# A change to a kernel

A Trainium2 kernel in raw Bass. Each change is traced through the code before it is run; then its result is given, and at the end why.

## The inputs

The reference program's inputs, by name, type and shape:

~~~text
L0_attn_hidden_states: float32 [2, 1024, 256]
L0_attn_Wq: float32 [2048, 256]
L0_attn_Wk: float32 [2048, 256]
L0_attn_Wv: float32 [2048, 256]
L0_attn_conv_q: float32 [2048, 4]
L0_attn_conv_k: float32 [2048, 4]
L0_attn_conv_v: float32 [2048, 4]
L0_attn_A_log: float32 [16]
L0_attn_dt_bias: float32 [2048]
L0_attn_Wsv: float32 [128, 128]
L0_attn_Wb1: float32 [32, 3]
L0_attn_bb1: float32 [32]
L0_attn_Wb2: float32 [1, 32]
L0_attn_bb2: float32 [1]
L0_attn_Wa1: float32 [32, 3]
L0_attn_ba1: float32 [32]
L0_attn_Wa2: float32 [1, 32]
L0_attn_ba2: float32 [1]
L0_attn_Wg1: float32 [128, 256]
L0_attn_Wg2: float32 [2048, 128]
L0_attn_bg2: float32 [2048]
L0_attn_norm_w: float32 [128]
L0_attn_Wo: float32 [256, 2048]
L0_ffn_w1: float32 [704, 256]
L0_ffn_w2: float32 [704, 256]
L0_ffn_w3: float32 [256, 704]
L1_attn_Wq: float32 [2048, 256]
L1_attn_Wk: float32 [512, 256]
L1_attn_Wv: float32 [512, 256]
L1_attn_Wo: float32 [256, 2048]
L1_attn_bo: float32 [256]
L1_ffn_w_gate_up: float32 [2048, 256]
L1_ffn_w_down: float32 [256, 1024]
L2_attn_wq: float32 [256, 256]
L2_attn_bq: float32 [256]
L2_attn_wk: float32 [256, 32]
L2_attn_bk: float32 [32]
L2_attn_wv: float32 [256, 32]
L2_attn_bv: float32 [32]
L2_attn_wo: float32 [256, 256]
L2_attn_bo: float32 [256]
L2_ffn_gate_weight: float32 [16, 256]
L2_ffn_fc_up_blocks_scale: float32 [16, 16, 128]
L2_ffn_fc_up_global_scale: float32 [1]
L2_ffn_fc_down_blocks_scale: float32 [16, 8, 256]
L2_ffn_fc_down_global_scale: float32 [1]
L2_ffn_fc_up_qweights: int32 [16, 256, 128]
L2_ffn_fc_down_qweights: int32 [16, 128, 256]
L3_attn_qkv_w: float32 [6144, 256]
L3_attn_out_w: float32 [256, 2048]
L3_attn_gate_w: float32 [2048, 256]
L3_attn_norm_w: float32 [2048]
L3_ffn_router_w: float32 [8, 256]
L3_ffn_w_gate: float32 [8, 256, 176]
L3_ffn_w_up: float32 [8, 256, 176]
L3_ffn_w_down: float32 [8, 176, 256]
L3_ffn_sw_gate: float32 [256, 704]
L3_ffn_sw_up: float32 [256, 704]
L3_ffn_sw_down: float32 [704, 256]
L3_ffn_shared_gate_w: float32 [256]
~~~

## The kernel

This version passes the check below. Parts that the changes do not touch are left out, as marked.

~~~python
from contextlib import ExitStack
import numpy as np
import concourse.bass as bass
from concourse import mybir
ALU = mybir.AluOpType
ACT = mybir.ActivationFunctionType
F32 = mybir.dt.float32
I32 = mybir.dt.int32
AX = mybir.AxisListType.X
ds = bass.ds
P = 128
B, S, D = 2, 1024, 256
NT = B * S // P
KD = D // P
GRP = 512
NG = B * S // GRP
class Resident:
    pass
class Chain:
    def __init__(self, eng, sem, base):
        self.eng, self.sem, self.base, self.n, self.at = eng, sem, base, 0, {}
    def did(self, instruction, *step):
        instruction.then_inc(self.sem, 1)
        self.n += 1
        self.at[step] = self.n
        return self.n
    def after(self, *step):
        self.need(self.at[step])
    def need(self, step):
        self.eng.wait_ge(self.sem, self.base + step)
    def link(self, instruction):
        self.need(self.did(instruction))
def bc(ap, axis, n):
    v = ap.unsqueeze(axis)
    shape = list(v.shape)
    shape[axis] = n
    return v.to_broadcast(shape)
# ... lines 38 to 47 left out
def load_and_norm(nc, T, ins):
    with ExitStack() as c:
        sb = lambda n, s: c.enter_context(nc.sbuf_tensor("n0" + n, s, F32))
# ... lines 51 to 60 left out
        with nc.Block() as block:
# ... lines 62 to 68 left out
            def _(dve):
# ... lines 70 to 75 left out
                def normalise(g):
                    dve.wait_ge(squared, C * (g + 1))
                    nc.vector.tensor_scalar(var[:, g], var[:, g], 1.0 / D, 1e-5, ALU.mult, ALU.add).then_inc(var_ready, 1)
                    dve.wait_ge(rstd_ready, g + 1)
                    nc.vector.tensor_tensor(group(xn, g), group(xn, g), bc(rstd[:, g], 2, D), ALU.mult).then_inc(xn_ready, 1)
# ... lines 81 to 126 left out
BW = 1 << BL
# ... lines 128 to 137 left out
def delta_attention(nc, T, ins):
    with ExitStack() as c:
        sb = lambda n, s: c.enter_context(nc.sbuf_tensor("d_" + n, s, F32))
# ... lines 141 to 148 left out
        half = sb("half", [P, 1])
# ... lines 150 to 167 left out
        tot = sb("tot", [P, 2, 2 * GRP])
# ... lines 169 to 183 left out
        act_steps, pool_steps, dve_steps = sem("act_steps"), sem("pool_steps"), sem("dve_steps")
# ... lines 185 to 216 left out
        band = lambda r: slice(r * BW, (r + 1) * BW)
# ... lines 218 to 221 left out
        tok = lambda u: ((u % 2) * 2 + (u // 2) % 2) * GRP
# ... lines 223 to 233 left out
        with nc.Block() as block:
# ... lines 235 to 251 left out
            def _(pe):
# ... lines 253 to 257 left out
                def products(u, lv):
                    h = 1 << lv
                    if lv < BL:
                        out = lpd[:, 0:P].rearrange("p (x c m h) -> p x c m h", x=2, c=NC, h=h)
                        moving = kq[:, u % 2].rearrange("p x (c r m two h) -> p x c r m two h", c=NC, r=NB, two=2, h=h)
                        for k in range(NC):
                            for r in range(NB):
                                last = nc.tensor.matmul(out[band(r), :, k], kF[:, u % 2, blk(k, r)], moving[:, :, k, r, :, 1], start=True, stop=True,
                                                        tile_position=(0, BW * r), skip_group_check=True)
# ... lines 267 to 272 left out
                def in_blocks(at_col, left, right, blocks, shift_in, shift_out):
                    for k in range(NC):
                        for r in blocks:
                            i, o = band(r + shift_in), band(r + shift_out)
                            last = nc.tensor.matmul(xy[o, at_col + k * BW:at_col + (k + 1) * BW], left(i, k, r), right(i, k, r), start=True, stop=True,
                                                    tile_position=(i.start, o.start), skip_group_check=True)
# ... lines 279 to 284 left out
                for t in range(TURNS):
# ... lines 286 to 292 left out
                    if (u := unit(t, 3)) is not None:
# ... lines 294 to 296 left out
                        for j in range(8):
                            r, e = j % 4, j // 4
                            last = nc.tensor.matmul(fr[32 * r:32 * r + 32, 3, :], pick[:, e], sqs[:, j] if j < 7 else osq[:], start=(e == 0), stop=(e == 1),
                                                    tile_position=(0, 32 * r), skip_group_check=True)
# ... lines 301 to 1021 left out
def feed_forward(nc, T, name, NTL, kind, w, gates=None, pieces=None, prepare=None, raw=None, ternary=False, out=None, norms=NG):
# ... lines 1023 to 1026 left out
    with ExitStack() as c:
        sb = lambda n, s: c.enter_context(nc.sbuf_tensor(name + n, s, F32))
# ... lines 1029 to 1037 left out
        pg, py = psum("pg", [P, 2, parts, GRP]), psum("py", [P, 2, GRP])
# ... lines 1039 to 1056 left out
        with nc.Block() as block:
# ... lines 1058 to 1155 left out
            def _(dve):
# ... lines 1157 to 1175 left out
                def normalise(g):
                    dve.wait_ge(rstd_ready, g + 1)
                    nc.vector.tensor_tensor(xn[:], xn[:], bc(rstd[:], 2, D), ALU.mult).then_inc(xn_ready, 1)
# ... lines 1179 to 1217 left out
QT = S // P
RISE = [7, 0, 6, 1, 5, 2, 4, 3]
def causal_attention(nc, T, ins):
    with ExitStack() as c:
        sb = lambda n, s: c.enter_context(nc.sbuf_tensor("c_" + n, s, F32))
        sem = stage_semaphores(nc, c, "c_")
        wqo, wkv = sb("wqo", [P, 3, 2 * D]), sb("wkv", [P, 2, 2 * D])
        mask, bias = sb("mask", [P, P]), sb("bias", [P, D])
        kT, vt = sb("kT", [P, 2, S]), sb("vt", [P, 2, QT, P])
        qT = sb("qT", [P, 2, S])
        nmax, rsum, rinv = sb("nmax", [P, 4]), sb("rsum", [P, 4]), sb("rinv", [P, 4])
        pr, pT = sb("pr", [P, 2, S]), sb("pT", [P, 2, S])
        oT = sb("oT", [P, 2, P])
# ... lines 1231 to 1233 left out
        sc, tp, po, py = psum("sc", [P, 2, 2, GRP]), psum("tp", [P, 2, GRP]), psum("po", [P, GRP]), psum("py", [P, GRP])
# ... lines 1235 to 1237 left out
        sc_mm, diag, maxed, expd, rec = sem("sc_mm"), sem("diag"), sem("maxed"), sem("expd"), sem("rec")
# ... lines 1239 to 1241 left out
        LAST = slice((NG - 1) * GRP, NG * GRP)
        HEADS, GROUPS = B * H1, B * KV1
        STEPS = HEADS * QT
# ... lines 1245 to 1267 left out
        with nc.Block() as block:
# ... lines 1269 to 1285 left out
            def _(pe):
# ... lines 1287 to 1290 left out
                def keys(s, g):
# ... lines 1292 to 1303 left out
                def queries(h, g):
                    pe.wait_ge(head_loaded[h % 3], 16 * (h // 3) + 16)
                    k, x0 = bank(query_at[h, g]), batch(h) * S + g * GRP
                    for kd in range(KD):
                        last = nc.tensor.matmul(tp[:, k, :], wqo[:, h % 3, kd * P:(kd + 1) * P], T.xnT[:, kd, x0:x0 + GRP], start=(kd == 0), stop=(kd == KD - 1))
                    last.then_inc(tp_mm, 1)
# ... lines 1310 to 1365 left out
            def _(act):
                def arrived(use):
                    act.wait_ge(tp_mm, use + 1)
                    return use % 2
                def keys(s, g):
                    if s >= 2:
                        act.wait_ge(sc_mm, 4 * QT * (s - 1))
                    k = arrived(key_at[s, g])
                    nc.scalar.activation(kT[:, s % 2, g * GRP:(g + 1) * GRP], tp[:, k, :], ACT.Copy).then_inc(tp_read, 1)
                def values(s, g):
                    if s >= 2:
                        act.wait_ge(o_mm, 4 * QT * (s - 1))
                    k = arrived(value_at[s, g])
                    nc.scalar.activation(vt[:, s % 2, 4 * g:4 * g + 4].rearrange("p t d -> p (t d)"), tp[:, k, :], ACT.Copy).then_inc(tp_read, 1)
                def queries(h, g):
                    if h >= 2:
                        act.wait_ge(sc_mm, QT * (h - 1))
                    k = arrived(query_at[h, g])
                    nc.scalar.activation(qT[:, h % 2, g * GRP:(g + 1) * GRP], tp[:, k, :], ACT.Copy).then_inc(tp_read, 1)
                def probs(n):
                    w = (tile(n) + 1) * P
                    act.wait_ge(maxed, n + 1)
# ... lines 1388 to 1393 left out
                def heads_out(n):
# ... lines 1395 to 1397 left out
                    nc.scalar.activation(oT[:, n % 2], po[:, 0:P], ACT.Copy).then_inc(o_ready, 1)
# ... lines 1399 to 1407 left out
                for kd, into in enumerate((po, py)):
                    act.wait_ge(turned, kd + 1)
                    nc.scalar.activation(T.xnT[:, kd, LAST], into[:], ACT.Copy).then_inc(copied, 1)
                for n in range(STEPS):
# ... lines 1412 to 1414 left out
                    for k in range(chunks(n)):
# ... lines 1416 to 1419 left out
                        nc.scalar.activation(pT[:, n % 2, k * GRP:k * GRP + w], tp[:, b, 0:w], ACT.Copy).then_inc(tp_read, 1)
# ... lines 1421 to 1431 left out
            def _(pool):
# ... lines 1433 to 1436 left out
                nc.gpsimd.tensor_tensor(T.x[:], T.x[:], bc(bias[:], 1, NT), ALU.add).then_inc(biased, 1)
            @block.vector
            def _(dve):
# ... lines 1440 to 1443 left out
                nc.vector.tensor_tensor(xn[:], xt, bc(mean[:], 2, D), ALU.subtract).then_inc(centred, 1)
# ... lines 1445 to 1448 left out
                nc.vector.tensor_tensor(xn[:], xn[:], bc(rstd[:], 2, D), ALU.mult).then_inc(xn_ready, 1)
                dve.wait_ge(consts, 32)
                def row_max(n):
# ... lines 1452 to 1458 left out
                    nc.vector.tensor_reduce(nmax[:, n % 4:n % 4 + 1], sc[:, n % 2].rearrange("p k n -> p (k n)")[:, 0:(t + 1) * P], AX, ALU.max, negate=True).then_inc(maxed, 1)
# ... lines 1460 to 1479 left out
def store_gates(sp, gates, turned_rows, stored):
    by_band = gates.rearrange("(b q a i) -> q b a i", q=32, a=4, i=32)
    for a in range(4):
        sp.dma_start(by_band[:, :, a], turned_rows[32 * a:32 * a + 32, :].rearrange("q (b i) -> q b i", i=32)).then_inc(stored, 16)
    sp.wait_ge(stored, 64)
def two_best(nc, ch, E, p, rest, key, sel, both, top, tot, order, weights, floor, parts=(0, 1, 2, 3)):
    TTS = lambda o, a, b, op: ch.link(nc.vector.tensor_tensor(o, a, b, op))
    def pick():
        ch.link(nc.vector.tensor_reduce(top[:], rest[:], AX, ALU.max))
        TTS(key[:], rest[:], bc(top[:], 2, E), ALU.is_equal)
        TTS(key[:], key[:], bc(order[:, 16 - E:16], 1, NT), ALU.mult)
        ch.link(nc.vector.tensor_reduce(top[:], key[:], AX, ALU.max))
        TTS(sel[:], key[:], bc(top[:], 2, E), ALU.is_equal)
    if 0 in parts:
        ch.link(nc.vector.tensor_reduce(tot[:], p[:], AX, ALU.add))
        ch.link(nc.vector.reciprocal(tot[:], tot[:]))
        TTS(p[:], p[:], bc(tot[:], 2, E), ALU.mult)
        ch.link(nc.vector.tensor_copy(rest[:], p[:]))
    if 1 in parts:
        pick()
        ch.link(nc.vector.tensor_copy(both[:], sel[:]))
        ch.link(nc.vector.tensor_scalar(sel[:], sel[:], 2.0, None, ALU.mult))
        TTS(rest[:], rest[:], sel[:], ALU.subtract)
    if 2 in parts:
        pick()
        TTS(both[:], both[:], sel[:], ALU.add)
    if 3 in parts:
        TTS(p[:], p[:], both[:], ALU.mult)
        ch.link(nc.vector.tensor_reduce(tot[:], p[:], AX, ALU.add))
        if floor:
            ch.link(nc.vector.tensor_scalar(tot[:], tot[:], floor, None, ALU.add))
        ch.link(nc.vector.reciprocal(tot[:], tot[:]))
        TTS(weights, p[:], bc(tot[:], 2, E), ALU.mult)
H2, G2, D2 = 16, 2, 16
PAD = 32
ONE = 16.0
def rotary_attention(nc, T, ins):
    with ExitStack() as c:
        sb = lambda n, s: c.enter_context(nc.sbuf_tensor("r_" + n, s, F32))
        sem = stage_semaphores(nc, c, "r_")
        W = D + 2 * G2 * D2
        NR = H2 + G2
        wqkv, bqkv = sb("wqkv", [P, KD, W]), sb("bqkv", [P, W])
        wo, bo = sb("wo", [P, KD, D]), sb("bo", [P, D])
        cos, sin = sb("cos", [P, QT, D2]), sb("sin", [P, QT, D2])
        lin = sb("lin", [P, 4, W])
        rc, rs = sb("rc", [P, 4, NR, D2]), sb("rs", [P, 4, NR, D2])
# ... lines 1527 to 1533 stand in the diff
        rows, turned_rows = sb("rows", [P, E2, NT]), sb("turned_rows", [P, E2 * NT])
        rows_turned, rows_stored = sem("rows_turned"), sem("rows_stored")
        pT = sb("pT", [P, 3, 4, GRP])
        oT = sb("oT", [P, 2, 4, GRP])
        otok, rinv, oall = sb("otok", [P, 2, H2, PAD]), sb("rinv", [P, 2, H2]), sb("oall", [P, 2, D])
        oallT, ys = sb("oallT", [P, 2, KD, P]), sb("ys", [P, 2, D])
        ps = c.enter_context(nc.psum_tensor("r_ps", [P, 7, GRP], F32))
        out_ps = c.enter_context(nc.psum_tensor("r_out", [P, GRP], F32))
        loaded, late_loaded, zeroed, made, biased, v_ready = sem("loaded"), sem("late_loaded"), sem("zeroed"), sem("made"), sem("biased"), sem("v_ready")
        rows_mm, rows_read = sem("rows_mm"), sem("rows_read")
        cols_mm, cols_read = sem("cols_mm"), sem("cols_read")
        rc_ready, rs_ready, qp_ready, kp_ready = sem("rc"), sem("rs"), sem("qp"), sem("kp")
        maxed, av_mm, evacuated = sem("maxed"), sem("av_mm"), sem("evac")
        inverted, scaled, added = sem("inverted"), sem("scaled"), sem("added")
        logits_mm, logits_ready, softplus_ready, less_max, exp_ready = (sem("logits_mm"), sem("logits_ready"), sem("softplus"), sem("less_max"),
# ... lines 1549 to 1594 stand in the diff
                for dst, name in ((wqkv, "w2qkv"), (bqkv, "b2qkv"), (sin, "sin"), (cos, "cos")):
                    sp.dma_start(dst[:], ins[name]).then_inc(loaded, 16)
                for dst, name in ((wo, "w2o"), (bo, "b2o"), (gw, "gate2"), (order, "order")):
                    sp.dma_start(dst[:], ins[name]).then_inc(late_loaded, 16)
                sp.wait_ge(rows_turned, 1)
                store_gates(sp, T.gates2, turned_rows, rows_stored)
            @block.gpsimd
            def _(pool):
                nc.gpsimd.memset(qp[:, 0:4], 0.0).then_inc(zeroed, 1)
                pool.wait_ge(zeroed, 1)
                pool.wait_ge(loaded, 64)
                for t in range(NT):
                    if t < 12:
                        nc.gpsimd.memset(qp[:, t + 4], 0.0).then_inc(zeroed, 1)
                    pool.wait_ge(rows_read, t + 1)
                    lq = lin[:, t % 4, 0:NR * D2].rearrange("p (h d) -> p h d", d=D2)
# ... lines 1611 to 1613 left out
                    nc.gpsimd.tensor_tensor(rs[:, t % 4, :, 0:8], lq[:, :, 8:16], sin[:, t % QT:t % QT + 1, 0:8].to_broadcast([P, NR, D2 // 2]), ALU.mult).then_inc(rs_ready, 1)
                    pool.wait_ge(rs_ready, t + 1)
                    pool.wait_ge(rc_ready, t + 1)
                    nc.gpsimd.tensor_tensor(qp[:, t, :, 0:D2], rc[:, t % 4, 0:H2], rs[:, t % 4, 0:H2], ALU.add).then_inc(qp_ready, 1)
                pool.wait_ge(late_loaded, 64)
                nc.gpsimd.tensor_tensor(T.x[:], T.x[:], bc(bo[:], 1, NT), ALU.add).then_inc(biased, 1)
                pool.wait_ge(biased, 1)
                for t in range(NT):
                    pool.wait_ge(cols_read, y_slot[t] + 1)
                    nc.gpsimd.tensor_tensor(T.x[:, t, :], T.x[:, t, :], ys[:, t % 2, :], ALU.add).then_inc(added, 1)
                pool.wait_ge(added, NT)
            @block.tensor
            def _(pe):
                row, col = 0, 0
                pe.wait_ge(loaded, 64)
                def into_cols():
                    nonlocal col
                    if col_before[col] is not None:
                        pe.wait_ge(cols_read, col_before[col] + 1)
                    col += 1
                    return col_bank[col - 1]
                def into_rows():
                    nonlocal row
                    if row_before(row) is not None:
                        pe.wait_ge(rows_read, row_before(row) + 1)
                    row += 1
                    return row_pair(row - 1)
                def heads_transposed(t):
                    k = into_cols()
# ... lines 1643 to 1648 stand in the diff
                        last = nc.tensor.transpose(ps[:, k, g * P:(g + 1) * P], kp[:, t % 4, g].rearrange("p h d -> p (h d)"), T.ident[:])
                    last.then_inc(cols_mm, 1)
                for t in range(NT + 2):
                    if t < NT:
                        r = into_rows()
                        for kd in range(KD):
                            last = nc.tensor.matmul(ps[:, r, 0:W], T.xnT[:, kd, tok(t)], wqkv[:, kd], start=(kd == 0), stop=(kd == KD - 1))
                        last.then_inc(rows_mm, 1)
                    if t >= 2:
                        pe.wait_ge(qp_ready, t - 1)
                        heads_transposed(t - 2)
                        pe.wait_ge(kp_ready, t - 1)
# ... lines 1661 to 1675 stand in the diff
                def finish(t, part):
                    if part == 0:
                        pe.wait_ge(evacuated, 4 * (t // 4) + 4)
                        k = into_cols()
                        for j in range(4):
                            last = nc.tensor.transpose(ps[:, k, j * P:(j + 1) * P], oT[:, (t // 4) % 2, j, (t % 4) * P:(t % 4 + 1) * P], T.ident[:])
                        last.then_inc(cols_mm, 1)
                    elif part == 1:
                        pe.wait_ge(scaled, t + 1)
                        k = into_cols()
                        for kd in range(KD):
                            last = nc.tensor.transpose(ps[:, k, kd * P:(kd + 1) * P], oall[:, t % 2, kd * P:(kd + 1) * P], T.ident[:])
                        last.then_inc(cols_mm, 1)
                    else:
                        pe.wait_ge(cols_read, oT_slot[t] + 1)
                        k = into_cols()
# ... lines 1692 to 1740 stand in the diff
                    finish(t, 1)
                for t in range(12, 16):
                    finish(t, 2)
            @block.scalar
            def _(act):
                col = 0
                def from_cols():
                    nonlocal col
                    act.wait_ge(cols_mm, col + 1)
                    col += 1
                    return col_bank[col - 1]
                def queries(t):
                    k = from_cols()
                    nc.scalar.activation(qT[:, :, tok(t)], ps[:, k, :].rearrange("p (j i) -> p j i", j=4), ACT.Copy, scale=1.0 / D2).then_inc(cols_read, 1)
                def values(t):
                    act.wait_ge(rows_read, t + 1)
                    if t == 0:
                        act.wait_ge(made, 4)
                    nc.scalar.activation(v1[:, t, :, 0:D2], lin[:, t % 4, NR * D2:W].rearrange("p (g d) -> p g d", g=G2), ACT.Copy).then_inc(v_ready, 1)
                values(0)
                values(1)
                for t in range(NT):
                    if t + 2 < NT:
                        values(t + 2)
# ... lines 1765 to 1775 stand in the diff
                        if t >= 2:
                            act.wait_ge(scaled, t - 1)
                        nc.scalar.activation(otok[:, t % 2].rearrange("p h d -> p (h d)"), ps[:, k, :], ACT.Copy).then_inc(cols_read, 1)
                    elif part == 1:
                        if t >= 2:
                            act.wait_ge(cols_mm, y_slot[t - 2] + 1)
                        nc.scalar.activation(oallT[:, t % 2].rearrange("p k i -> p (k i)"), ps[:, k, 0:D], ACT.Copy).then_inc(cols_read, 1)
                    else:
# ... lines 1784 to 1818 stand in the diff
                    finish(t, 1)
                for t in range(12, 16):
                    finish(t, 2)
            @block.vector
            def _(dve):
                row = 0
                nc.vector.memset(kp[:], 0.0).then_inc(made, 1)
                nc.vector.memset(v1[:], 0.0).then_inc(made, 1)
                dve.wait_ge(made, 2)
                nc.vector.memset(kp[:, :, :, :, D2:D2 + 1], ONE).then_inc(made, 1)
                nc.vector.memset(v1[:, :, :, D2:D2 + 1], 1.0).then_inc(made, 1)
                dve.wait_ge(loaded, 64)
                dve.wait_ge(made, 4)
                def keys(t):
                    dve.wait_ge(rs_ready, t + 1)
                    dve.wait_ge(rc_ready, t + 1)
                    if t >= 4:
                        dve.wait_ge(cols_mm, 2 * (t - 4) + 2)
                    nc.vector.tensor_tensor(kp[:, t % 4, :, :, 0:D2], bc(rc[:, t % 4, H2:NR], 2, 4), bc(rs[:, t % 4, H2:NR], 2, 4), ALU.add).then_inc(kp_ready, 1)
                for t in range(NT):
                    dve.wait_ge(rows_mm, t + 1)
# ... lines 1840 to 1843 left out
                    nc.vector.tensor_tensor(lin[:, t % 4], ps[:, row_pair(t), 0:W], bqkv[:], ALU.add).then_inc(rows_read, 1)
                    dve.wait_ge(rows_read, t + 1)
                    nc.vector.tensor_tensor(rs[:, t % 4, :, 8:16], lin[:, t % 4, 0:NR * D2].rearrange("p (h d) -> p h d", d=D2)[:, :, 0:8],
                                            sin[:, t % QT:t % QT + 1, 8:16].to_broadcast([P, NR, D2 // 2]), ALU.mult)
                    nc.vector.tensor_tensor(rc[:, t % 4], lin[:, t % 4, 0:NR * D2].rearrange("p (h d) -> p h d", d=D2),
                                            cos[:, t % QT:t % QT + 1, :].to_broadcast([P, NR, D2]), ALU.mult).then_inc(rc_ready, 1)
                    if t:
                        keys(t - 1)
                keys(NT - 1)
                row = NT
                ch = Chain(dve, dve_steps, 0)
                def normalise(t):
                    dve.wait_ge(cols_read, o_slot[t] + 1)
                    if t >= 2:
                        dve.wait_ge(cols_mm, oT_slot[t - 2] + 1)
# ... lines 1859 to 1892 stand in the diff
NU3 = H3 // 2
E_Q, E_K, E_G, E_V, E_O, E_DEC, E_QD, E_KD, E_CD, E_NW, E_END = 0, 256, 512, 768, 1024, 1280, 1536, 1664, 1792, 1793, 1794
def decay_attention(nc, T, ins):
    with ExitStack() as c:
        sb = lambda n, s: c.enter_context(nc.sbuf_tensor("e_" + n, s, F32))
        sem = stage_semaphores(nc, c, "e_")
        wts = sb("wts", [P, 3, E_END])
        qkT, gT = sb("qkT", [P, 2, 2, GRP]), sb("gT", [P, 2, GRP])
        qdT, v = sb("qdT", [P, 2, GRP]), sb("v", [P, 2, 4, P])
        kvd, at = sb("kvd", [P, 2, 4, P]), sb("at", [P, 2, 2, 4, P])
        mid = sb("mid", [P, 2, 3, P])
        carry = sb("carry", [P, 2, NU3, P])
        osq, og = sb("osq", [P, 2, GRP]), sb("og", [P, 2, GRP])
        o = sb("o", [P, 2, GRP])
        acc = sb("acc", [P, 2, GRP])
        ms, rms = sb("ms", [P, 4]), sb("rms", [P, 4])
        gw, order = sb("gw", [P, KD, E3 + 1]), sb("order", [P, E2])
        lg, e1, p, key, sel, both = [sb(n, [P, NT, E3]) for n in ("lg", "e1", "p", "key", "sel", "both")]
        top, tot, zs = sb("top", [P, NT]), sb("tot", [P, NT]), sb("zs", [P, NT])
        rows, turned_rows = sb("rows", [P, E3 + 2, NT]), sb("turned_rows", [P, (E3 + 2) * NT])
        rows_turned, rows_stored = sem("rows_turned"), sem("rows_stored")
# ... lines 1914 to 1916 left out
        py = c.enter_context(nc.psum_tensor("e_py", [P, 2, GRP], F32))
# ... lines 1918 to 1923 left out
        gate_loaded, logits_ready, exp_ready, shared_ready, dve_steps = sem("gate_loaded"), sem("logits"), sem("exp"), sem("shared"), sem("dve_steps")
# ... lines 1925 to 1927 left out
        NGR = B * S // GRP
        N = NGR * NU3
# ... lines 1930 to 1933 left out
        with nc.Block() as block:
            @block.sync
            def _(sp):
                for n in range(N):
# ... lines 1938 to 1940 left out
                    if n == 2:
                        sp.dma_start(gw[:], ins["gate3"]).then_inc(gate_loaded, 16)
                        sp.dma_start(order[:], ins["order"]).then_inc(gate_loaded, 16)
                    if n == N - 2:
                        sp.wait_ge(rows_turned, 1)
                        store_gates(sp, T.gates3, turned_rows, rows_stored)
            @block.tensor
            def _(pe):
                slot = 0
                def into_mid():
                    nonlocal slot
                    if slot >= 3:
                        pe.wait_ge(md_read, slot - 2)
                    slot += 1
                    return (slot - 1) % 3
                for n in range(N + 2):
# ... lines 1957 to 2009 left out
                    if 0 <= u < N:
# ... lines 2011 to 2016 left out
                        for k in range(4):
                            for a in range(2):
                                last = nc.tensor.matmul(po[hf(a), tk(k)], v[:, u % 2, k, hf(a)], at[:, u % 2, a, k, :], start=(k == 0), stop=(first and k == 0),
                                                        tile_position=(0, a * D3), skip_group_check=True)
                        for k in range(1 if first else 0, 4):
                            for a in range(2):
                                s_k = mid[hf(a), u % 2, k - 1, hf(a)] if k else carry[hf(a), gu % 2, hu, hf(a)]
                                last = nc.tensor.matmul(po[hf(a), tk(k)], s_k, qdT[hf(a), u % 2, tk(k)], start=False, stop=True,
                                                        tile_position=(a * D3, a * D3), skip_group_check=True)
# ... lines 2026 to 2034 left out
            def _(act):
                for n in range(N + 1):
                    if n < N:
# ... lines 2038 to 2045 left out
                        nc.scalar.activation(gT[:, n % 2, :], pj[:, 0, :], ACT.Tanh, scale=0.5).then_inc(pj_read, 1)
# ... lines 2047 to 2179 left out
        sb = lambda n, s: c.enter_context(nc.sbuf_tensor(n, s, F32))
        T = Resident()
        T.x, T.xnT = sb("x_res", [P, NT, D]), sb("xnT", [P, KD, B * S])
        T.ident, T.ones, T.mhalf = sb("ident", [P, P]), sb("ones", [P, P]), sb("mhalf", [P, 1])
        T.ins = ins
        T.ternary = sb("ternary", [P, 3])
        T.gates2 = nc.dram_tensor("gates2", (E2 * B * S,), F32, kind="Internal").ap()
        T.gates3 = nc.dram_tensor("gates3", ((E3 + 2) * B * S,), F32, kind="Internal").ap()
        T.out = out
        early = c.enter_context(ExitStack())
        T.f0w, T.f0sums = [early.enter_context(nc.sbuf_tensor(n, s, F32)) for n, s in (("f0w", [P, F0, 3 * D]), ("f0sums", [P, F0 + 1, 3]))]
# ... lines 2191 to 2197 left out
E2, E3 = 16, 8
# ... lines 2199 to 2237 left out
def layout(v):
# ... lines 2239 to 2271 left out
    heads = lambda w, n: transposed(w).reshape(P, KD, n, P).transpose(2, 0, 1, 3).reshape(n, P, D)
# ... lines 2273 to 2308 left out
    both = lambda experts, shared: np.concatenate([l3f(experts).transpose(0, 2, 1).reshape(-1, D), l3f(shared).T])
# ... lines 2310 to 2323 left out
~~~

## The check

Each version is built for the chip and then run in the instruction-level simulator with its race detector on. The run must end, and the outputs must be finite and agree with the reference within bounds. A version can fail by a data race, a semaphore race, a deadlock, NaN or inf, wrong values, a read of memory that it has not written, or a refusal by the build. The simulator fills memory that was never written with NaN and refuses most reads of bytes that still belong to an earlier tile.

## Change 1, to the kernel above

~~~diff
--- before.py
+++ after.py
@@ -1527,7 +1527,7 @@
         qp, kp = sb("qp", [P, NT, H2, PAD]), sb("kp", [P, 4, G2, 4, PAD])
         qT, kT = sb("qT", [P, 4, B * S]), sb("kT", [P, G2, B * S])
         v1 = sb("v1", [P, NT, G2, PAD])
-        nm = sb("nm", [P, 2, 2, H2])
+        nm = sb("nm", [P, 2, 2, 4])
         gw, order = sb("gw", [P, KD, E2]), sb("order", [P, E2])
         lg, e1, p, key, sel, both = [sb(n, [P, NT, E2]) for n in ("lg", "e1", "p", "key", "sel", "both")]
         top, tot = sb("top", [P, NT]), sb("tot", [P, NT])
@@ -1549,46 +1549,48 @@
                                                                         sem("exp_ready"))
         act_steps, dve_steps = sem("act_steps"), sem("dve_steps")
         band = lambda i: slice(i * PAD, (i + 1) * PAD)
-        NP1 = 4 * QT * 2
-        STEPS = 64
         tok = lambda t: slice(t * P, (t + 1) * P)
-        FIRST_ROWS = NT + STEPS
+        SETS = B * S // GRP * 4
+        ROWS = 16 * SETS
+        LATE = 20
+        LAST = ROWS + LATE
+        TURNED, FREED = 18, ROWS + 2
         col_bank, col_before = [], []
         def add_cols(bank):
             before = max([u for u, k in enumerate(col_bank) if k == bank], default=None)
             col_bank.append(bank)
             col_before.append(before)
-        def row_pair(use):
-            if NT <= use < FIRST_ROWS:
-                return 2 * ((use - NT) % 3)
-            return 2 * (use % 2)
-        def row_before(use):
-            return max((u for u in range(use) if row_pair(u) == row_pair(use)), default=None)
-        exp_slot, o_slot, oT_slot, y_slot = {}, {}, {}, {}
-        slot = 2 * NT
-        last_group = None
-        for G in range(5):
-            if G == 4:
-                last_group = slot
-            for s in range(STEPS):
-                if G:
-                    if s % 2 == 0:
-                        exp_slot[32 * (G - 1) + s // 2] = slot
-                    slot += 2
-                slot += G < 4 and s >= 16 and s % 16 == 5
-                if G >= 2 and s % 16 in (1, 7, 13):
-                    (o_slot, oT_slot, y_slot)[(s % 16) // 6][4 * (G - 2) + s // 16] = slot
-                    slot += 1
-            slot += G < 4
+        row_pair = lambda use: 2 * (use % 2)
+        row_before = lambda use: use - 2 if use >= 2 else None
+        turns_set = lambda x: (x - TURNED) // 16 if x >= TURNED and (x - TURNED) % 16 == 0 and x < TURNED + ROWS else None
+        parts_at = {6: 0, 11: 1, 15: 2}
+        def finishes(y):
+            if y >= 64 and y % 16 in parts_at:
+                return 4 * (y // 64 - 1) + y % 64 // 16, parts_at[y % 16]
+            return None
+        exp_slot, q_slot, o_slot, oT_slot, y_slot = {}, {}, {}, {}, {}
+        for use in range(2 * NT):
+            add_cols(4 + use % 3)
+        for x in range(LAST):
+            y = x - LATE
+            free = 4 if x < FREED else 0
+            bank_for = lambda: free + len(col_bank) % (7 - free)
+            if y >= 0:
+                if y % 2 == 0:
+                    exp_slot[y // 2] = len(col_bank)
+                add_cols(bank_for())
+                add_cols(bank_for())
+            if turns_set(x) is not None:
+                q_slot[turns_set(x)] = len(col_bank)
+                add_cols(bank_for())
+            if finishes(y) is not None:
+                t, part = finishes(y)
+                (o_slot, oT_slot, y_slot)[part][t] = len(col_bank)
+                add_cols(bank_for())
         for part in range(3):
             for t in range(12, 16):
-                (o_slot, oT_slot, y_slot)[part][t] = slot
-                slot += 1
-        for use in range(slot):
-            if use >= last_group:
-                add_cols((use - last_group) % 6)
-            else:
-                add_cols(6 if 2 * NT <= use < 2 * NT + 4 else 4 + use % 3)
+                (o_slot, oT_slot, y_slot)[part][t] = len(col_bank)
+                add_cols(len(col_bank) % 7)
         with nc.Block() as block:
             @block.sync
             def _(sp):
@@ -1643,6 +1645,13 @@
                     for j in range(4):
                         last = nc.tensor.transpose(ps[:, k, j * P:(j + 1) * P], qp[:, t, 4 * j:4 * j + 4].rearrange("p h d -> p (h d)"), T.ident[:])
                     last.then_inc(cols_mm, 1)
+                def set_transposed(w):
+                    pe.wait_ge(maxed, 4 * w + 4)
+                    k = into_cols()
+                    for i in range(4):
+                        heads = qp[:, w // 4 * 4 + i, w % 4 * 4:w % 4 * 4 + 4].rearrange("p h d -> p (h d)")
+                        last = nc.tensor.transpose(ps[:, k, i * P:(i + 1) * P], heads, T.ident[:])
+                    last.then_inc(cols_mm, 1)
                 def keys_transposed(t):
                     k = into_cols()
                     for g in range(G2):
@@ -1661,15 +1670,15 @@
                         keys_transposed(t - 2)
                 pe.wait_ge(cols_read, 2 * NT)
                 pe.wait_ge(late_loaded, 64)
-                def outputs(G, n, h, last=1):
-                    N, j, kt, b = 32 * G + n, n // 8, n % 8, G // 2
+                def outputs(N, h, last=1):
+                    w, kt = N // 8, N % 8
                     x = slice(h * 2 * P, (last + 1) * 2 * P)
                     if h == 0:
                         pe.wait_ge(cols_read, exp_slot[N] + 4)
-                        if kt == 0 and (G or j):
-                            pe.wait_ge(evacuated, 4 * G + j)
+                        if kt == 0 and w:
+                            pe.wait_ge(evacuated, w)
                     for i in range(4):
-                        product = nc.tensor.matmul(out_ps[band(i), x], v1[:, b * QT + kt, j // 2, :], pT[:, N % 3, i, x],
+                        product = nc.tensor.matmul(out_ps[band(i), x], v1[:, w // 8 * QT + kt, w % 4 // 2, :], pT[:, N % 3, i, x],
                                                 start=(kt == 0 and h == 0), stop=(kt == 7 and last == 1), tile_position=(0, i * PAD))
                     if last:
                         product.then_inc(av_mm, 1)
@@ -1692,49 +1701,42 @@
                         for kd in range(KD):
                             last = nc.tensor.matmul(ps[:, k, 0:D], oallT[:, t % 2, kd], wo[:, kd], start=(kd == 0), stop=(kd == KD - 1))
                         last.then_inc(cols_mm, 1)
-                for G in range(5):
-                    for s in range(STEPS):
-                        if G < 4:
-                            t, j, half, i0 = 4 * G + s // 16, (s % 16) // 4, (s // 2) % 2, 2 - 2 * (s % 2)
-                            r = into_rows()
-                        for w in range(2):
-                            if G < 4:
-                                keys = slice((t // QT) * S + half * GRP, (t // QT) * S + (half + 1) * GRP)
-                                last = nc.tensor.matmul(ps[:, r + w, :], qT[band(i0 + w), j, tok(t)], kT[band(i0 + w), j // 2, keys], start=True, stop=True,
-                                                        tile_position=((i0 + w) * PAD, 0))
-                                if w:
-                                    last.then_inc(rows_mm, 1)
-                            if G:
-                                n, i, b = s // 2, 2 * (s % 2) + w, (G - 1) // 2
-                                jj, kt = n // 8, n % 8
-                                k = into_cols()
-                                nc.tensor.matmul(ps[:, k, :], kT[band(i), jj // 2, tok(b * QT + kt)], qT[band(i), jj, (G - 1) * GRP:G * GRP], start=True, stop=True,
-                                                 tile_position=(i * PAD, 0)).then_inc(cols_mm, 1)
-                        if G < 4 and s >= 16 and s % 16 == 5:
-                            pe.wait_ge(maxed, 4 * G + s // 16)
-                            heads_transposed(4 * G + s // 16 - 1)
-                        if G in (1, 2, 3) and s >= 4:
-                            outputs(G - 1, s // 2 - 2, s % 2, s % 2)
-                        if G == 4 and s % 2 == 1 and s >= 5:
-                            outputs(G - 1, s // 2 - 2, 0)
-                        if G == 4 and s % 2 == 1 and s < 32:
-                            t = s // 2
-                            for kd in range(KD):
-                                last = nc.tensor.matmul(ps[:, 6, t * E2:(t + 1) * E2], T.xnT[:, kd, tok(t)], gw[:, kd], start=(kd == 0), stop=(kd == KD - 1))
-                            if t == NT - 1:
-                                last.then_inc(logits_mm, 1)
-                        if G >= 2 and s % 16 in (1, 7, 13):
-                            finish(4 * (G - 2) + s // 16, (s % 16) // 6)
-                    if G < 4:
-                        pe.wait_ge(maxed, 4 * G + 4)
-                        heads_transposed(4 * G + 3)
-                    if G:
-                        outputs(G - 1, 30, 0)
-                        outputs(G - 1, 31, 0)
-                    if G < 4:
-                        pe.wait_ge(cols_read, col)
-                    if G in (0, 3):
-                        pe.wait_ge(rows_read, row)
+                for x in range(LAST):
+                    y = x - LATE
+                    if x < ROWS:
+                        t, j, half, i0 = x // 64 * 4 + x % 16 // 4, x % 64 // 16, (x // 2) % 2, 2 - 2 * (x % 2)
+                        r = into_rows()
+                        keys = slice((t // QT) * S + half * GRP, (t // QT) * S + (half + 1) * GRP)
+                    if x == FREED:
+                        pe.wait_ge(rows_read, NT + ROWS)
+                    if y >= 0 and y % 16 == 0:
+                        pe.wait_ge(cols_read, q_slot[y // 16] + 1)
+                    for h in range(2):
+                        if x < ROWS:
+                            last = nc.tensor.matmul(ps[:, r + h, :], qT[band(i0 + h), j, tok(t)], kT[band(i0 + h), j // 2, keys], start=True, stop=True,
+                                                    tile_position=((i0 + h) * PAD, 0))
+                            if h:
+                                last.then_inc(rows_mm, 1)
+                        if y >= 0:
+                            w, kt, i = y // 16, y % 16 // 2, 2 * (y % 2) + h
+                            k = into_cols()
+                            nc.tensor.matmul(ps[:, k, :], kT[band(i), w % 4 // 2, tok(w // 8 * QT + kt)], qT[band(i), w % 4, w // 4 * GRP:(w // 4 + 1) * GRP],
+                                             start=True, stop=True, tile_position=(i * PAD, 0)).then_inc(cols_mm, 1)
+                    if x < NT:
+                        for kd in range(KD):
+                            last = nc.tensor.matmul(out_ps[:, x * E2:(x + 1) * E2], T.xnT[:, kd, tok(x)], gw[:, kd], start=(kd == 0), stop=(kd == KD - 1))
+                        if x == NT - 1:
+                            last.then_inc(logits_mm, 1)
+                    if turns_set(x) is not None:
+                        set_transposed(turns_set(x))
+                    if y == 4:
+                        pe.wait_ge(logits_ready, 1)
+                    if y >= 4:
+                        outputs(y // 2 - 2, y % 2, y % 2)
+                    if finishes(y) is not None:
+                        finish(*finishes(y))
+                outputs(8 * SETS - 2, 0)
+                outputs(8 * SETS - 1, 0)
                 for t in range(12, 16):
                     finish(t, 0)
                 for t in range(12, 16):
@@ -1765,11 +1767,14 @@
                     queries(t)
                     k = from_cols()
                     nc.scalar.activation(kT[:, :, tok(t)], ps[:, k, 0:2 * P].rearrange("p (j i) -> p j i", j=2), ACT.Copy).then_inc(cols_read, 1)
-                def evacuate(G, j):
-                    act.wait_ge(av_mm, 32 * G + 8 * j + 8)
-                    if G >= 2:
-                        act.wait_ge(cols_mm, o_slot[4 * (G - 2) + 3] + 1)
-                    nc.scalar.activation(oT[:, G % 2, j, :], out_ps[:], ACT.Copy).then_inc(evacuated, 1)
+                def set_queries(w):
+                    k = from_cols()
+                    nc.scalar.activation(qT[:, w % 4, w // 4 * GRP:(w // 4 + 1) * GRP], ps[:, k, :], ACT.Copy, scale=1.0 / D2).then_inc(cols_read, 1)
+                def evacuate(w):
+                    act.wait_ge(av_mm, 8 * w + 8)
+                    if w >= 8:
+                        act.wait_ge(cols_mm, o_slot[4 * (w // 4 - 2) + 3] + 1)
+                    nc.scalar.activation(oT[:, w // 4 % 2, w % 4, :], out_ps[:], ACT.Copy).then_inc(evacuated, 1)
                 def finish(t, part):
                     k = from_cols()
                     if part == 0:
@@ -1784,35 +1789,31 @@
                         if t >= 2:
                             act.wait_ge(added, t - 1)
                         nc.scalar.activation(ys[:, t % 2, :], ps[:, k, 0:D], ACT.Copy).then_inc(cols_read, 1)
-                for G in range(5):
-                    for s in range(STEPS):
-                        if G:
-                            N = 32 * (G - 1) + s // 2
-                            for w in range(2):
-                                i = 2 * (s % 2) + w
-                                k = from_cols()
-                                if i == 0 and N >= 3:
-                                    act.wait_ge(av_mm, N - 2)
-                                nc.scalar.activation(pT[:, N % 3, i, :], ps[:, k, :], ACT.Exp).then_inc(cols_read, 1)
-                        if G == 4 and s == 37:
-                            ch = Chain(act, act_steps, 0)
-                            act.wait_ge(logits_ready, 1)
-                            ch.link(nc.scalar.activation(e1[:], lg[:], ACT.Abs))
-                            ch.link(nc.scalar.activation(e1[:], e1[:], ACT.Exp, scale=-1.0))
-                            nc.scalar.activation(e1[:], e1[:], ACT.Ln, bias=T.ones[:, 0:1]).then_inc(softplus_ready, 1)
-                        if G == 4 and s == 43:
-                            act.wait_ge(less_max, 1)
-                            nc.scalar.activation(p[:], p[:], ACT.Exp).then_inc(exp_ready, 1)
-                        if G < 4 and s >= 16 and s % 16 == 5:
-                            queries(4 * G + s // 16 - 1)
-                        if G and s % 16 == 4 and s >= 16:
-                            evacuate(G - 1, s // 16 - 1)
-                        if G >= 2 and s % 16 in (1, 7, 13):
-                            finish(4 * (G - 2) + s // 16, (s % 16) // 6)
-                    if G < 4:
-                        queries(4 * G + 3)
-                    if G:
-                        evacuate(G - 1, 3)
+                for x in range(LAST):
+                    y = x - LATE
+                    if y >= 0:
+                        for h in range(2):
+                            i = 2 * (y % 2) + h
+                            k = from_cols()
+                            if i == 0 and y >= 6:
+                                act.wait_ge(av_mm, y // 2 - 2)
+                            nc.scalar.activation(pT[:, y // 2 % 3, i, :], ps[:, k, :], ACT.Exp).then_inc(cols_read, 1)
+                    if turns_set(x) is not None:
+                        set_queries(turns_set(x))
+                    if x == ROWS + 3:
+                        ch = Chain(act, act_steps, 0)
+                        act.wait_ge(logits_ready, 1)
+                        ch.link(nc.scalar.activation(e1[:], lg[:], ACT.Abs))
+                        ch.link(nc.scalar.activation(e1[:], e1[:], ACT.Exp, scale=-1.0))
+                        nc.scalar.activation(e1[:], e1[:], ACT.Ln, bias=T.ones[:, 0:1]).then_inc(softplus_ready, 1)
+                    if x == ROWS + 7:
+                        act.wait_ge(less_max, 1)
+                        nc.scalar.activation(p[:], p[:], ACT.Exp).then_inc(exp_ready, 1)
+                    if y >= 20 and y % 16 == 4:
+                        evacuate(y // 16 - 1)
+                    if finishes(y) is not None:
+                        finish(*finishes(y))
+                evacuate(SETS - 1)
                 for t in range(12, 16):
                     finish(t, 0)
                 for t in range(12, 16):
@@ -1859,34 +1860,35 @@
                     nc.vector.reciprocal(rinv[:, t % 2], otok[:, t % 2, :, D2]).then_inc(inverted, 1)
                     dve.wait_ge(inverted, t + 1)
                     nc.vector.tensor_tensor(oall[:, t % 2].rearrange("p (h d) -> p h d", d=D2), otok[:, t % 2, :, 0:D2], bc(rinv[:, t % 2], 2, D2), ALU.mult).then_inc(scaled, 1)
-                for G in range(5):
-                    for s in range(STEPS):
-                        if G < 4:
-                            t, j, half, i0 = 4 * G + s // 16, (s % 16) // 4, (s // 2) % 2, 2 - 2 * (s % 2)
-                            row += 1
-                            dve.wait_ge(rows_mm, row)
-                            if s % 16 == 0 and t >= 2:
-                                dve.wait_ge(maxed, t - 1)
-                            nc.vector.tensor_reduce(nm[:, t % 2, half, 4 * j + i0:4 * j + i0 + 2], ps[:, row_pair(row - 1):row_pair(row - 1) + 2], AX, ALU.max).then_inc(rows_read, 1)
-                            if s % 16 == 15:
-                                dve.wait_ge(rows_read, row)
-                                nc.vector.tensor_reduce(qp[:, t, :, D2], nm[:, t % 2].rearrange("p a h -> p h a"), AX, ALU.max, negate=True).then_inc(maxed, 1)
-                        if G >= 2 and s % 16 == 4:
-                            normalise(4 * (G - 2) + s // 16)
-                        if G == 4 and s == 33:
-                            dve.wait_ge(logits_mm, 1)
-                            nc.vector.tensor_copy(lg[:], ps[:, 6, 0:NT * E2].rearrange("p (t e) -> p t e", e=E2)).then_inc(logits_ready, 1)
-                        if G == 4 and s == 39:
-                            dve.wait_ge(softplus_ready, 1)
-                            ch.link(nc.vector.tensor_scalar(lg[:], lg[:], 0.0, None, ALU.min))
-                            ch.link(nc.vector.tensor_tensor(lg[:], lg[:], e1[:], ALU.subtract))
-                            ch.link(nc.vector.tensor_reduce(top[:], lg[:], AX, ALU.max))
-                            nc.vector.tensor_tensor(p[:], lg[:], bc(top[:], 2, E2), ALU.subtract).then_inc(less_max, 1)
-                        if G == 4 and s == 45:
-                            dve.wait_ge(exp_ready, 1)
-                            dve.wait_ge(late_loaded, 64)
-                            two_best(nc, ch, E2, p, e1, key, sel, both, top, tot, order, rows[:].rearrange("p e t -> p t e"), 1e-20)
-                            nc.vector.transpose(turned_rows[:], rows[:].rearrange("p e t -> p (e t)")).then_inc(rows_turned, 1)
+                for x in range(LAST):
+                    y = x - LATE
+                    if x < ROWS:
+                        t, j, half, i0 = x // 64 * 4 + x % 16 // 4, x % 64 // 16, (x // 2) % 2, 2 - 2 * (x % 2)
+                        c = x // 4
+                        row += 1
+                        dve.wait_ge(rows_mm, row)
+                        if x % 4 == 0 and c >= 2:
+                            dve.wait_ge(maxed, c - 1)
+                        nc.vector.tensor_reduce(nm[:, c % 2, half, i0:i0 + 2], ps[:, row_pair(row - 1):row_pair(row - 1) + 2], AX, ALU.max).then_inc(rows_read, 1)
+                        if x % 4 == 3:
+                            dve.wait_ge(rows_read, row)
+                            nc.vector.tensor_reduce(qp[:, t, 4 * j:4 * j + 4, D2], nm[:, c % 2].rearrange("p a h -> p h a"), AX, ALU.max, negate=True).then_inc(maxed, 1)
+                    if x == 17:
+                        dve.wait_ge(logits_mm, 1)
+                        nc.vector.tensor_copy(lg[:], out_ps[:, 0:NT * E2].rearrange("p (t e) -> p t e", e=E2)).then_inc(logits_ready, 1)
+                    if y >= 64 and y % 16 == 9:
+                        normalise(finishes(y - 3)[0])
+                    if x == ROWS + 5:
+                        dve.wait_ge(softplus_ready, 1)
+                        ch.link(nc.vector.tensor_scalar(lg[:], lg[:], 0.0, None, ALU.min))
+                        ch.link(nc.vector.tensor_tensor(lg[:], lg[:], e1[:], ALU.subtract))
+                        ch.link(nc.vector.tensor_reduce(top[:], lg[:], AX, ALU.max))
+                        nc.vector.tensor_tensor(p[:], lg[:], bc(top[:], 2, E2), ALU.subtract).then_inc(less_max, 1)
+                    if x == ROWS + 9:
+                        dve.wait_ge(exp_ready, 1)
+                        dve.wait_ge(late_loaded, 64)
+                        two_best(nc, ch, E2, p, e1, key, sel, both, top, tot, order, rows[:].rearrange("p e t -> p t e"), 1e-20)
+                        nc.vector.transpose(turned_rows[:], rows[:].rearrange("p e t -> p (e t)")).then_inc(rows_turned, 1)
                 for t in range(12, 16):
                     normalise(t)
 H3, D3 = 32, 64
~~~

### Trace

1. The hunks, in order.
 - `nm` shrinks to `[P, 2, 2, 4]`.
 - The slot tables change: one timeline `x`, with `y = x - 20`. Rows always use banks 0-3. Columns use banks 4-6, then 0-6 from `x = 258`. There are new `q_slot` and `parts_at` tables.
 - PE gains `set_transposed` (reads `qp`, waits on `maxed`). `outputs(N, h, last)` is renumbered but keeps `exp_slot[N] + 4`. The main loop is rewritten, and logits go into `out_ps`.
 - ACT gains `set_queries` (writes `qT`); `evacuate(w)` and the main loop are rewritten.
 - DVE takes row maxima per set of four heads, copies `lg` from `out_ps`, and runs `normalise` at `y % 16 == 9`.

2. `nm` and the row maxima. ROWS = 16*16 = 256 and LAST = 276. At x=0..3, c=0, the half and i0 pairs are (0,2),(0,0),(1,2),(1,0), so all eight entries of `nm[:, 0]` are written. `dve.wait_ge(rows_read, row)` precedes the second reduce. Buffer reuse at c=2 waits for `maxed >= 1`. At x=255, t = 3*4+3 = 15 and j = 3, so `qp[:, 15, 12:16, D2]` is written. Full coverage. The local `c` sits inside `_(dve)` and does not disturb the `c` used by the outer lambdas.

3. Row banks. `row_pair(use)` is 0 or 2, each taking two banks; `row_before` is use-2, and `into_rows` waits for its read. Rows stop at x=255. At x=258 `pe.wait_ge(rows_read, NT + ROWS)`, which is 272, covers every row reader before columns enter banks 0-3. That closes the handover, although `col_before` is None for those banks.

4. Logits in `out_ps`. For x<16 the slice is 16 columns, up to column 256. Each group is closed before the next starts, so the clearing by `start` of the bank's bits, which the Trainium skill gives under "PSUM — Partial Sum Buffer", harms no open sum. DVE waits for `logits_mm`, reads at x=17, and increments `logits_ready`. PE waits for it at y=4 (x=24), before the first `outputs`. No collision there.

5. Transposed sets and `qT`. Set w has its rows at x=16w..16w+15. `set_transposed(w)` runs at x=18+16w after `maxed >= 4w+4`. The ACT write to `qT` follows `cols_mm`, after those transposes and the earlier row matmuls. Uses at y=16w (x=16w+20) wait for `q_slot[w] + 1`. The last set, 15, turns at x=258. Ordered.

6. Possible cycles. `evacuate(w)` is at y=16w+20 and needs `outputs(8w+7, 1, 1)`, issued at y=16w+19. PE's kt=0 product at y=16w+20 follows both score matmuls that ACT consumes first, so ACT reaches `evacuate`. `finish` part 0 at y=64k+6 needs `evacuated >= 4k`, supplied at y=64k+4. `normalise` follows three positions later, and part 1 comes at 11. ACT's exp at y=2N waits for `av_mm >= N-2`, supplied at PE position 2N-1 by `outputs(N-3, 1, 1)`; this looks like PE might need ACT's later reads first. At PE y=2N-1 the three-bank waits only reach earlier slots, all of which ACT can read before that exp. The seven-bank waits are looser. No cycle found.

7. `oT` reuse. `evacuate(8)` at y=148 waits for `o_slot[3]`, placed at y=118. Ordered. The tail issues `outputs(126, 0)` and `outputs(127, 0)`, after y=255 gave `outputs(125, 1, 1)`, so all 128 products appear.

8. Does `pe.wait_ge(cols_read, exp_slot[N] + 4)` still cover all four `pT` bands? With e = `exp_slot[N]`, bands 0,1 are slots e,e+1 at y=2N, and bands 2,3 come at y=2N+1. The wait is exact only when no slot is inserted after the even y. The new code inserts at even y twice: `turns_set(x)` holds at y % 16 == 14, and `parts_at` has 6 for part 0. There the bands are e, e+1, e+3, e+4, so band 3 is read when `cols_read` is e+5. The wait asks for e+4, one short.

9. Does another PE wait cover it? `outputs(N, 0)` runs at y=2N+4, after that step's two `into_cols`. In the three-bank phase the last slot is at least e+10, and its predecessor in the bank is e+7, so PE has waited for e+8. All earlier cases close by that wait.

10. The seven-bank phase starts at y=238. N=119: e,e+1, set e+2, then e+3,e+4, then `finish` part 2 at y=239 takes e+5. Slots e+6..e+9 serve y=240,241, and e+10,e+11 serve y=242. The predecessor of e+11 is e+4, so the wait is for e+5. This one closes exactly, thanks to the extra slot.

11. N=123, y=246, where 246 % 16 = 6. `finishes(246)` gives t = 4*2+54//16 = 11, part 0. Slots:
 - y=246: e, e+1, then finish e+2
 - y=247: e+3, e+4
 - y=248: e+5, e+6
 - y=249: e+7, e+8
 - y=250: e+9, e+10

 The next finish is at y=251, too late. Counting from y=238, slot e is the 19th of the seven-bank region, so e+10 and e+3 share a bank, with nothing between. `into_cols` for e+10 waits for `cols_read >= e+4`. Then `outputs(123, 0, 0)` waits for e+4 again. Here kt = 123 % 8 = 3, so there is no `evacuated` wait. x=270 has no row wait. The `q_slot` wait was at y=240, and the y=246 finish wait concerned `evacuated` 12.

12. The accesses. ACT writes `pT[:, 0, 3, :]` (123 % 3 = 0) in the activation of slot e+4, whose completion is increment e+5. PE reads `pT[:, 0, i, 0:256]` for i=0..3 after e+4 only. ACT being in order says only that e+3 is complete, and nothing orders e+4 before the matmul. The overview page of the Trainium skill calls unsynchronised concurrent access a real hazard. The bytes were written for N=120, so this is not a never-written read.

13. Could a previous `av_mm` wait order the pair? That wait protects ACT's overwrite from older reads and runs the other way. y=254 inserts no set, since x=274 fails `x < TURNED + ROWS`, so N=127 has no gap. N=123 remains the one uncovered case.

14. Forecast: the slot tables, row handover, logits and `qT` rewrites hold. The inserted even-position slot leaves the band-3 exp of N=123 unordered with its product on PE. The missing edge exists on every schedule, and PE may run seven slots ahead, so a data race on `pT` is the expected first failure. Stale values would only be its consequence.

Verdict before the run: it fails with a data race (chance of passing: 5 in 100).

### Result

The version failed with a data race.

~~~text
RaceCondition: Single-core race (core 0)
READ(r_pT) without proper synchronization with prior op WRITE(r_pT) which is Activation instruction #4961, but this READ is only synchronized with Activation instructions through #4960.
Prior Instruction I-58610 : ACT Activation wait:S[r_cols_mm]>=578 out=[dt.float32@r_pT_set+1536:[[6144, 128], [1, 512]]] in=[dt.float32@r_ps_set+1536:[[3584, 128], [1, 512]], 0, 1, 0] func=ActivationFunctionType.Exp  update:S[r_cols_read]++1
Current Instruction I-57109 :  PE Matmult out=[dt.float32@r_out_set+49152:[[512, 32], [1, 256]]] in=[dt.float32@r_pT_set+1536:[[6144, 128], [1, 256]], dt.float32@r_v1_set+736:[[1024, 128], [1, 32]]] start_tensor_calc=False stop_tensor_calc=False tile_size=(128, 32) tile_position=(0, 96) 
~~~

## Trying a fix

Steps 11 and 12 found this: `r_cols_mm>=578` is slot 577, N=123's fourth exponential, so e = 573. The Matmult at `tile_position=(0, 96)` reads its band after count 577 only. The repair anchors `exp_slot` at the odd position, covering every inserted slot, including step 8's set transposes.

~~~diff
--- before.py
+++ after.py
@@ -1577,5 +1577,5 @@
             bank_for = lambda: free + len(col_bank) % (7 - free)
             if y >= 0:
-                if y % 2 == 0:
+                if y % 2 == 1:
                     exp_slot[y // 2] = len(col_bank)
                 add_cols(bank_for())
@@ -1675,5 +1675,5 @@
                     x = slice(h * 2 * P, (last + 1) * 2 * P)
                     if h == 0:
-                        pe.wait_ge(cols_read, exp_slot[N] + 4)
+                        pe.wait_ge(cols_read, exp_slot[N] + 2)
                         if kt == 0 and w:
                             pe.wait_ge(evacuated, w)
~~~

The table now holds the slot of band 2, so two more cover bands 2 and 3 wherever a slot is inserted; for N=123 the wait becomes 578. ACT reaches that activation without needing PE's product for N=123, so no cycle appears. No semaphore, buffer or bank changes. The remaining risk is a fault in the last positions or the tail that the race hid; their waits recount cleanly. Chance of passing: 90 in 100.

The patched version passed the check.

The pass confirms that waiting through N=123's fourth band removes the reported race, and that no deadlock or later fault shows in the simulator; the patched version was not run on a chip. The patch cures the fault. Where no slot is inserted, the wait still asks for the same count as before. The two hunks change one sum and were rightly tested together.

## Why change 1 failed

The rule comes from the code's own counts: some wait that PE passes before its read must cover the last producer's increment. The kernel before the change met it with the same `+ 4`, because its extra slots were added only after odd `s`, never between the two pairs of bands. A chip would be exposed too: the overview page of the Trainium skill says engines run in parallel and synchronise only through semaphores, so PE could read values left from N=120.

The trace in hindsight. Steps 8, 9, 11, 12 and 13 decided it, above all step 11, which names N=123 and the bank wait that falls one increment short. Step 10's N=119 also recounts: e=555, slot 566 follows 559 in its bank, so 560 is awaited, which is all that band 3 needs. The `finish` and `normalise` lines that the cycle check in step 6 uses all stand in the printed kernel or in the diff, and its positions recount. The patched version settles the doubts about deadlock, row handover, logits and `qT` for the simulator's check, since it leaves those lines unchanged.

To carry over. When a schedule change inserts slots into a shared counter, recount every wait written as a first slot plus a constant, at each position where a slot can be inserted. Where such a wait falls short, test whether another wait, such as a bank-reuse wait, covers the gap for each number of banks in rotation.
